# Reworked ordering of the mean hand-over on the Activation engine, with side and base weight storage and address registers rearranged

A Trainium2 kernel in raw Bass, reviewed for correctness before it was run.

## The reference

~~~python
import numpy as np
import jax
import jax.numpy as jnp
def _softmax(x, axis=-1):
    return jax.nn.softmax(x, axis=axis)
def _gelu(x):
    return jax.nn.gelu(x, approximate=True)
def _silu(x):
    return jax.nn.silu(x)
def _sigmoid(x):
    return jax.nn.sigmoid(x)
def _layernorm(x, axis=-1, eps=1e-5):
    m = jnp.mean(x, axis=axis, keepdims=True)
    v = jnp.var(x, axis=axis, keepdims=True)
    return (x - m) / jnp.sqrt(v + eps)
def _scatter_add(tgt, idx, src, axis=0):
    return tgt.at[idx].add(src)
def _segment_sum(src, seg, n):
    return jax.ops.segment_sum(src, seg, n)
kernel_name = 'mk_conv_preact_d1_conv_nchw768_4b3d23'
def setup_inputs(seed: int = 0):
    np.random.seed(seed)
    _w = jnp.asarray
    def _rec_inputs():
        import jax
        import jax.numpy as jnp
        _gk = jax.random.key(seed)
        x = -4.65e-05 + 0.9999 * jax.random.normal(jax.random.fold_in(_gk, 1), (16, 768, 64, 64), jnp.float32)
        return x
    x = _rec_inputs()
    def _L0_conv_setup():
        import jax, jax.numpy as jnp
        from jax import lax
        import numpy as np
        H = W = 64
        SCALE = 64.0
        STRIDE = 16
        CHAN_PER_POS = 16
        KSIZE = 3
        SIGMA = 0.5
        BATCH = 16
        def _init_offset_grid():
            offs = []
            n = 3
            for ih in range(-n, n + 1):
                for iw in range(-n, n + 1):
                    if ih == 0 and iw == 0:
                        continue
                    offs.append([iw * STRIDE / SCALE, ih * STRIDE / SCALE])
            return np.array(offs, dtype=np.float32)
        def _displace(x, offset):
            B, C, h, w = x.shape
            F_off = offset.shape[0]
            bind = C // F_off
            off_px = offset * SCALE
            off_int = lax.stop_gradient(jnp.round(off_px))
            sub = off_px - off_int
            dx = jnp.repeat(off_int[:, 0].astype(jnp.int32), bind)
            dy = jnp.repeat(off_int[:, 1].astype(jnp.int32), bind)
            iy = jnp.arange(h)[None, :] - dy[:, None]
            ix = jnp.arange(w)[None, :] - dx[:, None]
            vy = (iy >= 0) & (iy < h)
            vx = (ix >= 0) & (ix < w)
            iyc = jnp.clip(iy, 0, h - 1)
            ixc = jnp.clip(ix, 0, w - 1)
            ch = jnp.arange(C)
            shifted = x[:, ch[:, None, None], iyc[:, :, None], ixc[:, None, :]]
            mask = (vy[:, :, None] & vx[:, None, :]).astype(x.dtype)
            shifted = shifted * mask[None]
            r = jnp.arange(KSIZE, dtype=x.dtype) - KSIZE // 2
            fx = r[None, :]
            fy = r[:, None]
            kx = fx[None] + sub[:, 0][:, None, None]
            ky = fy[None] + sub[:, 1][:, None, None]
            kern = jnp.exp(-(kx * kx + ky * ky) / (2.0 * SIGMA * SIGMA))
            kern = kern / kern.sum(axis=(1, 2), keepdims=True)
            kern_c = jnp.repeat(kern, bind, axis=0)
            out = lax.conv_general_dilated(shifted, kern_c[:, None, :, :], window_strides=(1, 1), padding='SAME', feature_group_count=C, dimension_numbers=('NCHW', 'OIHW', 'NCHW'))
            return out
        key = jax.random.key(seed)
        k1, k2 = jax.random.split(key)
        C = 48 * CHAN_PER_POS
        x = jax.random.normal(k1, (BATCH, C, H, W), dtype=jnp.float32)
        offset = jnp.asarray(_init_offset_grid()) + 0.01 * jax.random.normal(k2, (48, 2), dtype=jnp.float32)
        return {'x': x, 'offset': offset}
    _L0_conv_all = _L0_conv_setup()
    _L0_conv_in = {k: v for k, v in _L0_conv_all.items() if k in ('offset', )}
    del _L0_conv_all
    return {
        "x": x,
        "L0_conv_offset": _L0_conv_in["offset"],
    }
def reference(x, L0_conv_offset):
    import jax
    import jax.numpy as jnp
    def _L0_conv_ref(x, offset):
        import jax, jax.numpy as jnp
        from jax import lax
        import numpy as np
        H = W = 64
        SCALE = 64.0
        STRIDE = 16
        CHAN_PER_POS = 16
        KSIZE = 3
        SIGMA = 0.5
        BATCH = 16
        def _init_offset_grid():
            offs = []
            n = 3
            for ih in range(-n, n + 1):
                for iw in range(-n, n + 1):
                    if ih == 0 and iw == 0:
                        continue
                    offs.append([iw * STRIDE / SCALE, ih * STRIDE / SCALE])
            return np.array(offs, dtype=np.float32)
        def _displace(x, offset):
            B, C, h, w = x.shape
            F_off = offset.shape[0]
            bind = C // F_off
            off_px = offset * SCALE
            off_int = lax.stop_gradient(jnp.round(off_px))
            sub = off_px - off_int
            dx = jnp.repeat(off_int[:, 0].astype(jnp.int32), bind)
            dy = jnp.repeat(off_int[:, 1].astype(jnp.int32), bind)
            iy = jnp.arange(h)[None, :] - dy[:, None]
            ix = jnp.arange(w)[None, :] - dx[:, None]
            vy = (iy >= 0) & (iy < h)
            vx = (ix >= 0) & (ix < w)
            iyc = jnp.clip(iy, 0, h - 1)
            ixc = jnp.clip(ix, 0, w - 1)
            ch = jnp.arange(C)
            shifted = x[:, ch[:, None, None], iyc[:, :, None], ixc[:, None, :]]
            mask = (vy[:, :, None] & vx[:, None, :]).astype(x.dtype)
            shifted = shifted * mask[None]
            r = jnp.arange(KSIZE, dtype=x.dtype) - KSIZE // 2
            fx = r[None, :]
            fy = r[:, None]
            kx = fx[None] + sub[:, 0][:, None, None]
            ky = fy[None] + sub[:, 1][:, None, None]
            kern = jnp.exp(-(kx * kx + ky * ky) / (2.0 * SIGMA * SIGMA))
            kern = kern / kern.sum(axis=(1, 2), keepdims=True)
            kern_c = jnp.repeat(kern, bind, axis=0)
            out = lax.conv_general_dilated(shifted, kern_c[:, None, :, :], window_strides=(1, 1), padding='SAME', feature_group_count=C, dimension_numbers=('NCHW', 'OIHW', 'NCHW'))
            return out
        return _displace(x, offset)
    def _gn(v, G=32, eps=1e-5):
        B_, C_, H_, W_ = v.shape
        g = v.reshape(B_, G, C_ // G, H_, W_)
        m = jnp.mean(g, axis=(2, 3, 4), keepdims=True)
        s = jnp.var(g, axis=(2, 3, 4), keepdims=True)
        return ((g - m) / jnp.sqrt(s + eps)).reshape(v.shape)
    def _ln_c(v, eps=1e-6):
        m = jnp.mean(v, axis=1, keepdims=True)
        s = jnp.var(v, axis=1, keepdims=True)
        return (v - m) / jnp.sqrt(s + eps)
    def _ln_t(v, eps=1e-5):
        m = jnp.mean(v, axis=-1, keepdims=True)
        s = jnp.var(v, axis=-1, keepdims=True)
        return (v - m) / jnp.sqrt(s + eps)
    def _to_tokens(v):
        B_, C_, H_, W_ = v.shape
        return v.reshape(B_, C_, H_ * W_).transpose(0, 2, 1)
    def _from_tokens(t, like):
        B_, C_, H_, W_ = like.shape
        return t.transpose(0, 2, 1).reshape(B_, C_, H_, W_)
    x = x + _L0_conv_ref(_gn(x), L0_conv_offset)
    return x
_drawn_inputs = setup_inputs
def setup_inputs(seed=0):
    import zlib
    import numpy as np
    out = dict(_drawn_inputs(seed))
    spreads = {}
    factors = {}
    for name, (base, spread) in spreads.items():
        noise = np.random.default_rng([zlib.crc32(name.encode()), seed]).standard_normal(out[name].shape)
        drawn = base * np.exp(spread * noise) if base else spread * noise
        out[name] = jnp.asarray(drawn.astype(out[name].dtype))
    for name, factor in factors.items():
        out[name] = (out[name] * factor).astype(out[name].dtype)
    return out
~~~

## The kernel before

This version failed with a data race:

~~~text
RaceCondition: Single-core race (core 0)
WRITE(small) without proper synchronization with prior op READ(small) which is Activation instruction #22, but this WRITE is only synchronized with Activation instructions through #20.
Prior Instruction I-2733 : ACT Activation out=[dt.float32@frame_set:R[Activation_tmp_2731][[8466, 128], [83, 50], [1, 64]]] in=[dt.float32@xs_set:R[Activation_tmp_2723][[41152, 128], [1, 3200]], dt.float32@small_set+11:[[54, 128], [1, 1]], 1, 0] func=ActivationFunctionType.Identity  update:S[frame_ready]++1
Current Instruction I-2787 : ACT Activation out=[dt.float32@small_set+9:[[54, 128], [1, 3]]] in=[dt.float32@small_set+6:[[54, 128], [1, 3]], 0, 1, 0] func=ActivationFunctionType.Copy  update:S[fill_mean_ready]++1
~~~

~~~python
import concourse.bass as bass
from concourse import mybir
from contextlib import ExitStack
def build(nc, x, offset, out):
    f32 = mybir.dt.float32
    i32 = mybir.dt.int32
    bf16 = mybir.dt.bfloat16
    ALU = mybir.AluOpType
    ACT = mybir.ActivationFunctionType
    P = 128
    POSITIONS, HALVES, BIND, IMAGES, H, W = x.shape
    assert BIND * IMAGES == P
    PIX = H * W
    CHANNELS = POSITIONS * BIND
    GROUPS = 32
    GROUP_CH = CHANNELS // GROUPS
    GROUP_N = GROUP_CH * PIX
    UT = 3
    HALF = P // 2
    BLOCKS = POSITIONS // UT
    UNITS = BLOCKS * HALVES
    TILES = UNITS * UT
    SLOTS = 10
    SCALE = 64.0
    EPS = 1e-5
    BANK = 512
    CHUNKS = PIX // BANK
    SIDES = [H, 50, 34, 18]
    LEAST = [0] + [H + 1 - s for s in SIDES[1:]]
    MOST = [a - 1 for a in LEAST[1:]] + [H]
    PAD = max(m + s - H for m, s in zip(MOST, SIDES))
    LEFT = PAD + 1
    PITCH = W + LEFT
    FRAME_ROWS = PAD + H + PAD + 2
    PAIRS = [(9, 4), (3, 13), (5, 0), (7, 2), (10, 14), (8, 1), (6, 11), (12, 15)]
    ORDER = [(block, half) for pair in PAIRS for half in range(HALVES) for block in pair]
    x_tiles = x.rearrange("j t c b h w -> j t (c b) (h w)")
    out_tiles = out.rearrange("j t c b h w -> j t (c b) (h w)")
    def of_tile(tiles, n):
        block, half = ORDER[n // UT]
        return tiles[block * UT + n % UT, half]
    WORDS = 4
    KIND, TO, FROM, COLUMN = range(WORDS)
    ROW_BITS = (H - SIDES[-1]).bit_length()
    ctx = ExitStack()
    with ctx:
        def sb(name, shape, dt=f32):
            return ctx.enter_context(nc.sbuf_tensor(name, shape, dt))
        def pb(name, shape, dt=f32):
            return ctx.enter_context(nc.psum_tensor(name, shape, dt))
        def sem(name):
            return ctx.enter_context(nc.semaphore(name))
        xs = sb("xs", [P, SLOTS * PIX + 2 * TILES])
        frame = sb("frame", [P, FRAME_ROWS * PITCH])
        smooth = sb("smooth", [P, PIX + 1])
        unused = sb("unused", [P, PIX], bf16)
        bands = sb("bands", [P, 2 * BIND, IMAGES])
        halves = sb("halves", [P, 2, BIND, IMAGES])
        small = sb("small", [P, 54])
        zeros = small[:, 0:1]
        eps = small[:, 1:2]
        power = small[:, 2:5]
        mean_sum = small[:, 5:6]
        neg_mean = small[:, 6:9]
        fill_mean = small[:, 9:12]
        squares = small[:, 12:15]
        var = small[:, 15:18]
        rstd0, fix, rstd = (small[:, 18 + i * UT:18 + (i + 1) * UT] for i in range(3))
        col_flat = small[:, 27:45]
        own_mean = small[:, 45:48]
        own_sum = small[:, 48:49]
        mean_64 = small[:, 49:51]
        spread = small[:, 51:53]
        last_sum = small[:, 53:54]
        col_w = col_flat.rearrange("p (u k) -> p u k", k=3)
        side_w = xs[:, SLOTS * PIX:SLOTS * PIX + 2 * TILES].rearrange("p (n k) -> p n k", k=2)
        base_w = sb("base_w", [P, POSITIONS, 3])
        words = sb("words", [P, WORDS * (TILES + 1)], i32)
        fills = sb("fills", [P, TILES], i32)
        setup = smooth[:, 0:11 * 2 * POSITIONS].rearrange("p (n f a) -> p n f a", n=11, a=2)
        off = setup[:, 0]
        whole = setup[:, 1]
        rest = setup[:, 2]
        tmp = setup[:, 3]
        norm = setup[:, 4]
        kind = setup[:, 5]
        shrink = setup[:, 6]
        e = setup[:, 7:10]
        left = setup[:, 10, :, 0]
        side = setup[:, 10, :, 1]
        TURNS = TILES // SLOTS + 1
        slot_of = smooth[:, 26 * TILES:26 * TILES + TURNS * SLOTS]
        word_of = words[:, 0:WORDS * TILES].rearrange("p (n k) -> p n k", k=WORDS)
        given = smooth[:, 21 * TILES:21 * TILES + 2 * POSITIONS].rearrange("p (f a) -> p f a", a=2)
        residues = smooth[:, 22 * TILES:22 * TILES + P].rearrange("p (b c) -> p b c", c=BIND)
        residue = smooth[:, 22 * TILES + P:22 * TILES + P + IMAGES]
        MID = BIND // 2
        sum_ps = pb("sum_ps", [P, BANK])
        mean_ps = pb("mean_ps", [P, BANK])
        var_ps = pb("var_ps", [P, UT, BANK])
        frame_v = frame[:, :].rearrange("p (r c) -> p r c", c=PITCH)
        loaded = [sem(f"loaded{s}") for s in range(SLOTS)]
        stored = [sem(f"stored{s}") for s in range(SLOTS)]
        offset_loaded = sem("offset_loaded")
        pool_step = sem("pool_step")
        pool_ready = sem("pool_ready")
        constants_ready = sem("constants_ready")
        slots_ready = sem("slots_ready")
        border_zero = sem("border_zero")
        fills_ready = sem("fills_ready")
        scalar_own_ready = sem("scalar_own_ready")
        vector_sum_ready = sem("vector_sum_ready")
        vector_own_ready = sem("vector_own_ready")
        own_ps_ready = sem("own_ps_ready")
        last_sum_ready = sem("last_sum_ready")
        mean_64_ready = sem("mean_64_ready")
        spread_ready = sem("spread_ready")
        selectors_ready = sem("selectors_ready")
        exp_args_ready = sem("exp_args_ready")
        exps_ready = sem("exps_ready")
        setup_step = sem("setup_step")
        table_ready = sem("table_ready")
        sums_ready = sem("sums_ready")
        mean_sum_ready = sem("mean_sum_ready")
        mean_ps_ready = sem("mean_ps_ready")
        neg_mean_ready = sem("neg_mean_ready")
        fill_mean_ready = sem("fill_mean_ready")
        squares_ready = sem("squares_ready")
        var_ps_ready = sem("var_ps_ready")
        var_ready = sem("var_ready")
        rstd_step = sem("rstd_step")
        col_w_ready = sem("col_w_ready")
        frame_ready = sem("frame_ready")
        half_smooth = sem("half_smooth")
        smooth_ready = sem("smooth_ready")
        centre_added = sem("centre_added")
        above_added = sem("above_added")
        tile_done = sem("tile_done")
        block = ctx.enter_context(nc.Block())
        def slot_px(n, a=0, b=PIX):
            s = n % SLOTS
            return xs[:, s * PIX + a:s * PIX + b]
        def choose(engine, value, low, high, emit, scale=1):
            if high - low == 1:
                emit(low)
                return
            middle = (low + high) // 2
            with engine.If(value < middle * scale):
                choose(engine, value, low, middle, emit, scale)
            with engine.Else():
                choose(engine, value, middle, high, emit, scale)
        @block.sync
        def _(sp):
            sp.dma_start(given[:, :, :], offset.partition_broadcast(P)).then_inc(offset_loaded, 16)
            def load(n):
                if n >= SLOTS:
                    sp.wait_ge(stored[n % SLOTS], 16 * (n // SLOTS))
                sp.dma_start(slot_px(n), of_tile(x_tiles, n)).then_inc(loaded[n % SLOTS], 16)
            def store(n):
                sp.wait_ge(tile_done, n + 2)
                sp.dma_start(of_tile(out_tiles, n), slot_px(n)).then_inc(stored[n % SLOTS], 16)
            for n in range(SLOTS):
                load(n)
            EARLY = [(), (0, 1), (), (2,), (3,), (4, 5)]
            AGAIN = [(-1,), (0,), (1,), (), (2, 3), (4,)]
            next_load = SLOTS
            for n in range(TILES):
                store(n)
                for i in (EARLY if n < len(EARLY) else AGAIN)[n % len(EARLY)]:
                    m = n - n % len(EARLY) + i + SLOTS
                    if next_load <= m < TILES:
                        for k in range(next_load, m + 1):
                            load(k)
                        next_load = m + 1
            for k in range(next_load, TILES):
                load(k)
            for s in range(SLOTS):
                sp.wait_ge(stored[s], 16 * len(range(s, TILES, SLOTS)))
        @block.gpsimd
        def _(pool):
            V = nc.gpsimd
            V.memset(zeros, 0.0)
            V.memset(eps, EPS).then_inc(constants_ready, 1)
            V.memset(residues[:, :, :], 0.0).then_inc(pool_step, 1)
            V.memset(bands[:, :, :], 0.0)
            V.memset(halves[:, :, :, :], 0.0)
            pool.wait_ge(pool_step, 1)
            V.affine_select(out=residues[:, :, :], in_=residues[:, :, :], compare_op=ALU.not_equal, fill=1.0, base=0,
                            pattern=[[-1, IMAGES], [-IMAGES, BIND]], channel_multiplier=1).then_inc(pool_ready, 1)
            V.memset(power, -0.5)
            for s in range(SLOTS):
                V.memset(slot_of.rearrange("p (n s) -> p n s", s=SLOTS)[:, :, s], float(s * PIX))
            for i in range(2 * UT):
                V.memset(word_of[:, :, COLUMN].rearrange("p (u i) -> p u i", i=2 * UT)[:, :, i], 3 * i)
            V.memset(words[:, WORDS * TILES:], 0).then_inc(slots_ready, 1)
            pool.wait_ge(table_ready, 1)
            STEPS = 1 + 2 * UT
            def weights(u):
                now = u % 2
                pool.wait_ge(var_ready, u + 1)
                V.tensor_tensor(rstd0, var, power, ALU.pow).then_inc(rstd_step, 1)
                pool.wait_ge(rstd_step, STEPS * u + 1)
                for i in range(UT):
                    column = slice(i, i + 1)
                    V.tensor_scalar(fix[:, column], var[:, column], rstd0[:, column], rstd0[:, column],
                                    ALU.mult, ALU.mult).then_inc(rstd_step, 1)
                    pool.wait_ge(rstd_step, STEPS * u + 2 * i + 2)
                    V.tensor_scalar(rstd[:, column], fix[:, column], -0.5, 1.5,
                                    ALU.mult, ALU.add).then_inc(rstd_step, 1)
                    pool.wait_ge(rstd_step, STEPS * u + 2 * i + 3)
                    if u >= 2 and i == 0:
                        pool.wait_ge(tile_done, UT * (u - 1) + 1)
                    position = u // (2 * HALVES) * 2 * UT + (u * UT + i) % (2 * UT)
                    V.tensor_scalar(col_w[:, now * UT + i, :], base_w[:, position, :], rstd0[:, column],
                                    rstd[:, column], ALU.mult, ALU.mult).then_inc(col_w_ready, 1)
            for u in range(UNITS):
                weights(u)
        @block.tensor
        def _(pe):
            pe.wait_ge(selectors_ready, 1)
            by_band = bands[:, :, :].rearrange("p c b -> p (c b)")
            by_half = halves[:, :, :, :].rearrange("p h c b -> p (h c b)")
            SECOND, ALL, FIRST = by_band[:, 0:P], by_band[:, HALF:HALF + P], by_band[:, P:2 * P]
            OF_FIRST, SAME, OF_SECOND = by_half[:, 0:P], by_half[:, HALF:HALF + P], by_half[:, P:2 * P]
            def sums(u, tiles, chunks=range(CHUNKS)):
                if u >= 2 and 0 in tiles:
                    pe.wait_ge(mean_sum_ready, u - 1)
                for i in tiles:
                    n = u * UT + i
                    pe.wait_ge(loaded[n % SLOTS], 16 * (n // SLOTS + 1))
                    for c in chunks:
                        last = nc.tensor.matmul(sum_ps[:, :], (FIRST, SAME, SECOND)[i],
                                                slot_px(n, c * BANK, (c + 1) * BANK),
                                                start=(i == 0 and c == 0), stop=(i == UT - 1 and c == CHUNKS - 1))
                    if i == UT - 1:
                        last.then_inc(sums_ready, 1)
            def last_sums():
                pe.wait_ge(last_sum_ready, 1)
                nc.tensor.matmul(sum_ps[:, 0:1], SECOND, last_sum, start=False, stop=True).then_inc(sums_ready, 1)
            def means(u):
                pe.wait_ge(mean_sum_ready, u)
                if u >= 2:
                    pe.wait_ge(neg_mean_ready, u)
                nc.tensor.matmul(mean_ps[:, 0:1], OF_FIRST, mean_sum, start=True, stop=True)
                nc.tensor.matmul(mean_ps[:, 1:2], SAME, mean_sum, start=True, stop=True)
                nc.tensor.matmul(mean_ps[:, 2:3], OF_SECOND, mean_sum, start=True, stop=True).then_inc(mean_ps_ready, 1)
            def first_means():
                first, middle, last = (own_mean[:, i:i + 1] for i in range(UT))
                pe.wait_ge(scalar_own_ready, 1)
                nc.tensor.matmul(var_ps[:, 0, 0:1], ALL, first, start=True, stop=False)
                nc.tensor.matmul(var_ps[:, 1, 0:1], FIRST, first, start=True, stop=False)
                pe.wait_ge(scalar_own_ready, 2)
                nc.tensor.matmul(var_ps[:, 0, 0:1], OF_FIRST, middle, start=False, stop=True)
                nc.tensor.matmul(var_ps[:, 1, 0:1], SAME, middle, start=False, stop=False)
                nc.tensor.matmul(var_ps[:, 2, 0:1], OF_SECOND, middle, start=True, stop=False)
                pe.wait_ge(vector_own_ready, 1)
                nc.tensor.matmul(var_ps[:, 1, 0:1], SECOND, last, start=False, stop=True)
                nc.tensor.matmul(var_ps[:, 2, 0:1], ALL, last, start=False, stop=True).then_inc(own_ps_ready, 1)
            def first_variances():
                pe.wait_ge(neg_mean_ready, 1)
                pe.wait_ge(spread_ready, 2)
                pe.wait_ge(squares_ready, 2)
                first, middle, last = (squares[:, i:i + 1] for i in range(UT))
                first_spread, middle_spread = (spread[:, i:i + 1] for i in range(2))
                nc.tensor.matmul(var_ps[:, 0, 0:1], ALL, first, start=True, stop=False)
                nc.tensor.matmul(var_ps[:, 0, 0:1], ALL, first_spread, start=False, stop=False)
                nc.tensor.matmul(var_ps[:, 0, 0:1], OF_FIRST, middle, start=False, stop=False)
                nc.tensor.matmul(var_ps[:, 0, 0:1], OF_FIRST, middle_spread, start=False, stop=True)
                nc.tensor.matmul(var_ps[:, 1, 0:1], FIRST, first, start=True, stop=False)
                nc.tensor.matmul(var_ps[:, 1, 0:1], FIRST, first_spread, start=False, stop=False)
                nc.tensor.matmul(var_ps[:, 1, 0:1], SAME, middle, start=False, stop=False)
                nc.tensor.matmul(var_ps[:, 1, 0:1], SAME, middle_spread, start=False, stop=False)
                nc.tensor.matmul(var_ps[:, 2, 0:1], OF_SECOND, middle, start=True, stop=False)
                nc.tensor.matmul(var_ps[:, 2, 0:1], OF_SECOND, middle_spread, start=False, stop=False)
                pe.wait_ge(squares_ready, UT)
                nc.tensor.matmul(var_ps[:, 1, 0:1], SECOND, last, start=False, stop=True)
                nc.tensor.matmul(var_ps[:, 2, 0:1], ALL, last, start=False, stop=True).then_inc(var_ps_ready, 1)
            def variances(u):
                first, middle, last = (squares[:, i:i + 1] for i in range(UT))
                pe.wait_ge(var_ready, u)
                pe.wait_ge(squares_ready, UT * u + 1)
                nc.tensor.matmul(var_ps[:, 0, 0:1], ALL, first, start=True, stop=False)
                nc.tensor.matmul(var_ps[:, 1, 0:1], FIRST, first, start=True, stop=False)
                pe.wait_ge(squares_ready, UT * u + 2)
                nc.tensor.matmul(var_ps[:, 0, 0:1], OF_FIRST, middle, start=False, stop=True)
                nc.tensor.matmul(var_ps[:, 1, 0:1], SAME, middle, start=False, stop=False)
                nc.tensor.matmul(var_ps[:, 2, 0:1], OF_SECOND, middle, start=True, stop=False)
                pe.wait_ge(squares_ready, UT * u + 3)
                nc.tensor.matmul(var_ps[:, 1, 0:1], SECOND, last, start=False, stop=True)
                nc.tensor.matmul(var_ps[:, 2, 0:1], ALL, last, start=False, stop=True).then_inc(var_ps_ready, 1)
            first_means()
            for u in range(UNITS):
                if not u:
                    sums(u + 1, range(1), range(5))
                    first_variances()
                    sums(u + 1, range(1), range(5, CHUNKS))
                    sums(u + 1, range(1, UT - 1))
                    last_sums()
                    means(u + 1)
                elif u + 1 < UNITS:
                    early = UT if u % 2 else UT - 1
                    sums(u + 1, range(early))
                    variances(u)
                    sums(u + 1, range(early, UT))
                    means(u + 1)
                else:
                    variances(u)
        @block.scalar
        def _(act):
            act.wait_ge(constants_ready, 1)
            beside = frame_v[:, PAD:PAD + H, 0:LEFT]
            above = frame[:, 0:PAD * PITCH]
            below = frame[:, (PAD + H) * PITCH:]
            for border in (beside, above, below):
                nc.scalar.activation(border, zeros.unsqueeze(1).to_broadcast(border.shape) if border is beside
                                     else zeros.to_broadcast(border.shape), ACT.Copy).then_inc(border_zero, 1)
            entry = act.alloc_register("entry")
            slot = act.alloc_register("slot")
            def load_fill(n):
                act.reg_load(entry, fills[0:1, bass.ds(n, 1)])
            def fill_frame(u, i, last=False):
                word = act.snap(entry, min_val=0, max_val=(len(SIDES) << ROW_BITS) - 1)
                row = word & (1 << ROW_BITS) - 1
                rows_kind = act.snap(word >> ROW_BITS)
                base = act.snap(slot, min_val=0, max_val=(SLOTS - 1) * PIX)
                source = act.snap(base + row * W)
                target = act.snap(row * PITCH + PAD * PITCH)
                first = isinstance(u, int) and u == 0 and i == 0
                done = None if first else act.snap(u * UT + i)
                def emit(k):
                    rows = SIDES[k]
                    a = source.with_bounds(min_val=0, max_val=(SLOTS - 1) * PIX + (H - rows) * W)
                    b = target.with_bounds(min_val=PAD * PITCH, max_val=(PAD + H - rows) * PITCH)
                    if not first:
                        act.wait_ge(smooth_ready, done)
                    nc.scalar.activation(
                        frame[:, bass.ds(b, rows * PITCH)].rearrange("p (r c) -> p r c", c=PITCH)[:, :, LEFT:LEFT + W],
                        xs[:, bass.ds(a, rows * W)].rearrange("p (r c) -> p r c", c=W),
                        ACT.Identity, bias=fill_mean[:, i:i + 1]).then_inc(frame_ready, 1)
                choose(act, rows_kind, 0, len(SIDES), emit)
                if not last:
                    load_fill(u * UT + i + 1)
                    act.reg_mov(slot, (base + PIX) % (SLOTS * PIX))
            def own_means(i):
                act.wait_ge(loaded[i], 16)
                if i:
                    act.wait_ge(squares_ready, i)
                nc.scalar.activation(unused[:, :], slot_px(i), ACT.Copy, scale=-1.0 / PIX,
                                     accum_out=own_mean[:, i:i + 1]).then_inc(scalar_own_ready, 1)
            def square_own(i):
                act.wait_ge(scalar_own_ready, i + 1)
                nc.scalar.activation(unused[:, :], slot_px(i), ACT.Square, bias=own_mean[:, i:i + 1],
                                     accum_out=squares[:, i:i + 1]).then_inc(squares_ready, 1)
            def first_means():
                act.wait_ge(own_ps_ready, 1)
                nc.scalar.activation(neg_mean, var_ps[:, :, 0], ACT.Copy,
                                     scale=1.0 / GROUP_CH).then_inc(neg_mean_ready, 1)
                nc.scalar.activation(fill_mean, var_ps[:, :, 0], ACT.Copy,
                                     scale=1.0 / GROUP_CH).then_inc(fill_mean_ready, 1)
                nc.scalar.activation(mean_64, var_ps[:, 0:2, 0], ACT.Copy,
                                     scale=64.0 / GROUP_CH).then_inc(mean_64_ready, 1)
                act.wait_ge(neg_mean_ready, 1)
                act.wait_ge(fill_mean_ready, 1)
                act.wait_ge(mean_64_ready, 1)
            def sum_last():
                n = 2 * UT - 1
                act.wait_ge(loaded[n], 16)
                act.wait_ge(squares_ready, UT)
                nc.scalar.activation(unused[:, :], slot_px(n), ACT.Copy, accum_out=last_sum).then_inc(last_sum_ready, 1)
            def first_spread(i):
                nc.scalar.activation(spread[:, i:i + 1], own_mean[:, i:i + 1], ACT.Square, scale=-64.0,
                                     bias=mean_64[:, i:i + 1]).then_inc(spread_ready, 1)
            def sum_means(u):
                act.wait_ge(sums_ready, u)
                nc.scalar.activation(sum_ps[:, :], sum_ps[:, :], ACT.Copy, scale=-1.0 / (GROUP_N * IMAGES),
                                     accum_out=mean_sum).then_inc(mean_sum_ready, 1)
            def means(u):
                act.wait_ge(mean_ps_ready, u)
                nc.scalar.activation(neg_mean, mean_ps[:, 0:UT], ACT.Copy).then_inc(neg_mean_ready, 1)
                act.wait_ge(neg_mean_ready, u + 1)
            def means_to_fill(u):
                nc.scalar.activation(fill_mean, neg_mean, ACT.Copy).then_inc(fill_mean_ready, 1)
                act.wait_ge(fill_mean_ready, u + 1)
            def square(u, i):
                n = u * UT + i
                act.wait_ge(squares_ready, n)
                nc.scalar.activation(unused[:, :], xs[:, bass.ds(n % SLOTS * PIX, PIX)], ACT.Square,
                                     bias=neg_mean[:, i:i + 1],
                                     accum_out=squares[:, i:i + 1]).then_inc(squares_ready, 1)
            def variances(u, first=False):
                act.wait_ge(var_ps_ready, u + 1)
                if not first:
                    act.wait_ge(col_w_ready, UT * u)
                nc.scalar.activation(var, var_ps[:, :, 0], ACT.Identity, bias=eps,
                                     scale=1.0 / GROUP_N).then_inc(var_ready, 1)
            def unit_of(u, large, ahead=True, first=False, near_end=False):
                fill_frame(u, 0)
                if first:
                    for i in range(2):
                        first_spread(i)
                    square(u, UT - 1)
                if ahead and not large:
                    sum_means(u + 1)
                variances(u, first)
                if first:
                    sum_last()
                    fill_frame(u, 1)
                    sum_means(u + 1)
                    means(u + 1)
                    act.wait_ge(last_sum_ready, 1)
                    square(u + 1, 0)
                    fill_frame(u, 2)
                    means_to_fill(u + 1)
                    square(u + 1, 1)
                    square(u + 1, 2)
                    return
                if near_end:
                    fill_frame(u, 1)
                    fill_frame(u, 2)
                    sum_means(u + 1)
                    means(u + 1)
                    means_to_fill(u + 1)
                    for i in range(UT):
                        square(u + 1, i)
                    return
                if large:
                    fill_frame(u, 1)
                    sum_means(u + 1)
                    means(u + 1)
                    square(u + 1, 0)
                    square(u + 1, 1)
                elif ahead:
                    means(u + 1)
                    square(u + 1, 0)
                    fill_frame(u, 1)
                    square(u + 1, 1)
                else:
                    fill_frame(u, 1)
                fill_frame(u, 2, last=not ahead)
                if ahead:
                    means_to_fill(u + 1)
                    square(u + 1, 2)
            own_means(0)
            act.wait_ge(exp_args_ready, 1)
            nc.scalar.activation(e[:, :, :, :], e[:, :, :, :], ACT.Exp, scale=-2.0).then_inc(exps_ready, 1)
            square_own(0)
            own_means(1)
            square_own(1)
            act.reg_mov(slot, 0)
            act.wait_ge(fills_ready, 1)
            load_fill(0)
            first_means()
            act.wait_ge(border_zero, 3)
            unit_of(0, large=True, first=True)
            act.addr_align(256, max_nops=0)
            with act.Fori(0, UNITS // 2 - 2) as pair:
                unit_of(act.snap(2 * pair + 1), large=False)
                unit_of(act.snap(2 * pair + 2), large=True)
            unit_of(UNITS - 3, large=False)
            unit_of(UNITS - 2, large=True, near_end=True)
            unit_of(UNITS - 1, large=False, ahead=False)
        @block.vector
        def _(dve):
            steps = [0]
            def chained(ins):
                steps[0] += 1
                ins.then_inc(setup_step, 1)
                dve.wait_ge(setup_step, steps[0])
            V = nc.vector
            dve.wait_ge(pool_ready, 1)
            chained(V.tensor_reduce(residue, residues[:, :, :], mybir.AxisListType.X, ALU.add))
            V.tensor_copy(bands[:, MID:MID + BIND, :], residue.unsqueeze(1).to_broadcast([P, BIND, IMAGES]))
            V.tensor_copy(halves[0:HALF, 0], residue[0:HALF].unsqueeze(1).to_broadcast([HALF, BIND, IMAGES]))
            chained(V.tensor_copy(halves[HALF:P, 1], residue[HALF:P].unsqueeze(1).to_broadcast([HALF, BIND, IMAGES])))
            V.engine_nop().then_inc(selectors_ready, 1)
            dve.wait_ge(offset_loaded, 16)
            for b, at in enumerate(block for pair in PAIRS for block in pair):
                last = V.tensor_copy(off[:, b * UT:(b + 1) * UT, :], given[:, at * UT:(at + 1) * UT, :])
            chained(last)
            def by_tile(table):
                return table.rearrange("p (j h t) -> p j h t", h=HALVES, t=2 * UT)
            def for_halves(column):
                return column.rearrange("p (j t) -> p j t", t=2 * UT).unsqueeze(2).to_broadcast(
                    [P, len(PAIRS), HALVES, 2 * UT])
            FAR, ROUNDER = 1024.0, 1.5 * 2.0 ** 23
            chained(V.tensor_scalar(off[:, :, :], off[:, :, :], SCALE, FAR, ALU.mult, ALU.min))
            chained(V.tensor_scalar(off[:, :, :], off[:, :, :], -FAR, None, ALU.max))
            chained(V.tensor_scalar(whole[:, :, :], off[:, :, :], ROUNDER, None, ALU.add))
            chained(V.tensor_scalar(whole[:, :, :], whole[:, :, :], ROUNDER, None, ALU.subtract))
            chained(V.tensor_tensor(rest[:, :, :], off[:, :, :], whole[:, :, :], ALU.subtract))
            chained(V.tensor_scalar(left, whole[:, :, 0], 0.0, None, ALU.is_lt))
            chained(V.tensor_scalar(side, left, -2.0, 1.0, ALU.mult, ALU.add))
            chained(V.tensor_tensor(rest[:, :, 0], rest[:, :, 0], side, ALU.mult))
            for k in range(3):
                chained(V.tensor_scalar(tmp[:, :, :], rest[:, :, :], float(k - 1), None, ALU.add))
                last = V.tensor_tensor(e[:, k], tmp[:, :, :], tmp[:, :, :], ALU.mult)
                if k < 2:
                    chained(last)
            last.then_inc(exp_args_ready, 1)
            chained(V.tensor_scalar(whole[:, :, :], whole[:, :, :], float(H), -float(H), ALU.min, ALU.max))
            size_d, below = tmp, norm
            chained(V.scalar_tensor_tensor(size_d[:, :, :], whole[:, :, :], -1.0, whole[:, :, :],
                                           ALU.mult, ALU.max))
            for n, least in enumerate(LEAST[1:]):
                step = float(SIDES[n] - SIDES[n + 1])
                to = kind if n == 0 else below
                chained(V.tensor_scalar(to[:, :, :], size_d[:, :, :], float(least), None, ALU.is_ge))
                if n == 0:
                    chained(V.tensor_scalar(shrink[:, :, :], to[:, :, :], step, None, ALU.mult))
                else:
                    chained(V.tensor_tensor(kind[:, :, :], kind[:, :, :], to[:, :, :], ALU.add))
                    chained(V.scalar_tensor_tensor(shrink[:, :, :], to[:, :, :], step, shrink[:, :, :],
                                                   ALU.mult, ALU.add))
            positive, window, code, start, first_row = below, size_d, off, rest, shrink
            chained(V.tensor_scalar(positive[:, :, :], whole[:, :, :], 0.0, None, ALU.is_gt))
            chained(V.tensor_tensor(start[:, :, :], shrink[:, :, :], positive[:, :, :], ALU.mult))
            chained(V.tensor_tensor(window[:, :, :], start[:, :, :], whole[:, :, :], ALU.subtract))
            chained(V.tensor_tensor(first_row[:, :, :], shrink[:, :, :], start[:, :, :], ALU.subtract))
            chained(V.scalar_tensor_tensor(code[:, :, 0], kind[:, :, 1], float(1 << ROW_BITS), first_row[:, :, 1],
                                           ALU.mult, ALU.add))
            chained(V.tensor_copy(by_tile(fills[:, :]), for_halves(code[:, :, 0])))
            V.engine_nop().then_inc(fills_ready, 1)
            chained(V.scalar_tensor_tensor(code[:, :, 0], kind[:, :, 1], float(len(SIDES)), kind[:, :, 0],
                                           ALU.mult, ALU.add))
            chained(V.tensor_scalar(code[:, :, 0], code[:, :, 0], -2.0, float(2 * (len(SIDES) ** 2 - 1)),
                                    ALU.mult, ALU.add))
            chained(V.tensor_tensor(by_tile(word_of[:, :, KIND]), for_halves(code[:, :, 0]), for_halves(left),
                                    ALU.add))
            chained(V.scalar_tensor_tensor(code[:, :, 1], start[:, :, 1], float(W), start[:, :, 0],
                                           ALU.mult, ALU.add))
            chained(V.scalar_tensor_tensor(code[:, :, 0], window[:, :, 1], float(PITCH), window[:, :, 0],
                                           ALU.mult, ALU.add))
            chained(V.tensor_scalar(by_tile(word_of[:, :, FROM]), for_halves(code[:, :, 0]),
                                    float(PAD * PITCH + LEFT), None, ALU.add))
            dve.wait_ge(slots_ready, 1)
            chained(V.tensor_tensor(by_tile(word_of[:, :, TO]), for_halves(code[:, :, 1]),
                                    by_tile(slot_of[:, 0:TILES]), ALU.add))
            dve.wait_ge(exps_ready, 1)
            chained(V.tensor_tensor(norm[:, :, :], e[:, 0], e[:, 1], ALU.add))
            chained(V.tensor_tensor(norm[:, :, :], norm[:, :, :], e[:, 2], ALU.add))
            chained(V.reciprocal(norm[:, :, :], norm[:, :, :]))
            chained(V.reciprocal(tmp[:, :, 0], e[:, 1, :, 0]))
            for k in range(2):
                chained(V.tensor_tensor(by_tile(side_w[:, :, k]), for_halves(e[:, 2 * k, :, 0]),
                                        for_halves(tmp[:, :, 0]), ALU.mult))
            chained(V.tensor_tensor(tmp[:, :, 0], e[:, 1, :, 0], norm[:, :, 0], ALU.mult))
            chained(V.tensor_tensor(tmp[:, :, 0], tmp[:, :, 0], norm[:, :, 1], ALU.mult))
            for k in range(3):
                last = V.tensor_tensor(base_w[:, :, k], e[:, k, :, 1], tmp[:, :, 0], ALU.mult)
            steps[0] += 1
            last.then_inc(setup_step, 1)
            dve.wait_ge(setup_step, steps[0])
            V.engine_nop().then_inc(table_ready, 1)
            dve.wait_ge(loaded[UT - 1], 16)
            V.tensor_reduce(own_sum, slot_px(UT - 1), mybir.AxisListType.X, ALU.add).then_inc(vector_sum_ready, 1)
            dve.wait_ge(vector_sum_ready, 1)
            V.tensor_scalar(own_mean[:, UT - 1:UT], own_sum, -1.0 / PIX, None, ALU.mult).then_inc(vector_own_ready, 1)
            V.engine_nop().then_inc(tile_done, 1)
            next_tile = [dve.alloc_register(name) for name in ("next_kind", "next_to", "next_from", "next_column")]
            done_count = dve.alloc_register("done_count")
            def smooth_tile(rows, cols, src, beside, behind, turn, dst, n, done, weights):
                under = xs[:, bass.ds(dst, rows * W)]
                def frame_window(at, cols):
                    v = frame[:, bass.ds(at, rows * PITCH)]
                    return v.rearrange("p (r c) -> p r c", c=PITCH)[:, :, 0:cols]
                def x_window(a, b):
                    return under.rearrange("p (r c) -> p r c", c=W)[:, a:b, 0:cols]
                sm = smooth[:, 0:rows * cols].rearrange("p (r c) -> p r c", c=cols)
                part = smooth[:, bass.ds(turn, rows * cols)].rearrange("p (r c) -> p r c", c=cols)[:, :, 0:cols - 1]
                dve.wait_ge(frame_ready, done)
                V.scalar_tensor_tensor(sm, frame_window(beside, cols), side_w[:, bass.ds(n, 1), 0], frame_window(src, cols),
                                       ALU.mult, ALU.add
                                       ).wait_op(tile_done, done_count, "sem-ge").then_inc(half_smooth, 1)
                dve.reg_load(next_tile, words[0:1, bass.ds(done * WORDS, WORDS)])
                V.scalar_tensor_tensor(part, frame_window(behind, cols - 1), side_w[:, bass.ds(n, 1), 1], part,
                                       ALU.mult, ALU.add
                                       ).wait_op(half_smooth, done_count, "sem-ge").then_inc(smooth_ready, 1)
                dve.wait_ge(col_w_ready, done)
                V.scalar_tensor_tensor(x_window(0, rows), sm, col_flat[:, bass.ds(weights + 1, 1)], x_window(0, rows),
                                       ALU.mult, ALU.add
                                       ).wait_op(smooth_ready, done_count, "sem-ge").then_inc(centre_added, 1)
                V.scalar_tensor_tensor(x_window(1, rows), sm[:, 0:rows - 1], col_flat[:, bass.ds(weights, 1)],
                                       x_window(1, rows), ALU.mult, ALU.add
                                       ).wait_op(centre_added, done_count, "sem-ge").then_inc(above_added, 1)
                V.scalar_tensor_tensor(x_window(0, rows - 1), sm[:, 1:rows], col_flat[:, bass.ds(weights + 2, 1)],
                                       x_window(0, rows - 1), ALU.mult, ALU.add
                                       ).wait_op(above_added, done_count, "sem-ge").then_inc(tile_done, 1)
            def tile_of(n):
                dve.reg_mov(done_count, n + 1)
                done = dve.snap(done_count, min_val=1, max_val=TILES)
                kind_of = dve.snap(next_tile[KIND], min_val=0, max_val=2 * len(SIDES) ** 2 - 1)
                turn = dve.snap(kind_of & 1, min_val=0, max_val=1)
                dst = dve.snap(next_tile[TO], min_val=0, max_val=SLOTS * PIX)
                src = dve.snap(next_tile[FROM], min_val=1, max_val=FRAME_ROWS * PITCH)
                beside = dve.snap(src + 2 * turn - 1)
                behind = dve.snap(src + 1 - turn)
                weights = dve.snap(next_tile[COLUMN], min_val=0, max_val=(2 * UT - 1) * 3)
                def emit(code):
                    ky, kx = divmod(len(SIDES) ** 2 - 1 - code, len(SIDES))
                    rows, cols = SIDES[ky], SIDES[kx]
                    most = (PAD + MOST[ky]) * PITCH + LEFT + MOST[kx]
                    smooth_tile(rows, cols, src.with_bounds(min_val=1, max_val=most),
                                beside.with_bounds(min_val=0, max_val=most + 1),
                                behind.with_bounds(min_val=1, max_val=most + 1), turn,
                                dst.with_bounds(min_val=0, max_val=(SLOTS - 1) * PIX + (H - rows) * W + W - cols),
                                n, done, weights)
                choose(dve, kind_of, 0, len(SIDES) ** 2, emit, 2)
            dve.reg_load(next_tile, words[0:1, 0:WORDS])
            dve.addr_align(256, max_nops=0)
            with dve.Fori(0, TILES) as n:
                tile_of(n)
def kernel(x, L0_conv_offset):
    import numpy as np
    import concourse.bacc as bacc
    from concourse.bass_utils import run_bass_kernel_spmd
    BATCH, CHANNELS, H, W = x.shape
    POSITIONS = L0_conv_offset.shape[0]
    BIND = CHANNELS // POSITIONS
    IMAGES = 128 // BIND
    HALVES = BATCH // IMAGES
    laid = np.asarray(x).reshape(HALVES, IMAGES, POSITIONS, BIND, H, W).transpose(2, 0, 3, 1, 4, 5)
    nc = bacc.Bacc("TRN2", target_bir_lowering=False, num_devices=1, dynamic_dma_scratch_size=1024)
    arrays = {"x_dram": np.ascontiguousarray(laid), "offset_dram": np.ascontiguousarray(L0_conv_offset)}
    aps = [nc.dram_tensor(name, a.shape, mybir.dt.from_np(a.dtype), kind="ExternalInput").ap()
           for name, a in arrays.items()]
    out = nc.dram_tensor("out_dram", laid.shape, mybir.dt.float32, kind="ExternalOutput").ap()
    build(nc, *aps, out)
    r = run_bass_kernel_spmd(nc, [arrays], core_ids=[0])
    back = r.results[0]["out_dram"].reshape(laid.shape).transpose(1, 3, 0, 2, 4, 5)
    return np.ascontiguousarray(back).reshape(BATCH, CHANNELS, H, W)
~~~

## The change

The change orders the rewrite of `fill_mean` behind the three frame fills that read it. It also moves the waits that ended `means` and `means_to_fill` from right after the producer to `square(u, 0)` and `fill_frame(u, 0)`, so the Activation engine stalls less. The side weights become two dense per-tile tables, and the base weights take their place in the tail of `xs`. Window addresses go through explicitly allocated registers that are snapped where they are used.

~~~diff
--- before.py
+++ after.py
@@ -49,9 +49,9 @@
         def pb(name, shape, dt=f32):
             return ctx.enter_context(nc.psum_tensor(name, shape, dt))
         def sem(name):
             return ctx.enter_context(nc.semaphore(name))
-        xs = sb("xs", [P, SLOTS * PIX + 2 * TILES])
+        xs = sb("xs", [P, SLOTS * PIX + 3 * POSITIONS])
         frame = sb("frame", [P, FRAME_ROWS * PITCH])
         smooth = sb("smooth", [P, PIX + 1])
         unused = sb("unused", [P, PIX], bf16)
         bands = sb("bands", [P, 2 * BIND, IMAGES])
@@ -72,10 +72,10 @@
         mean_64 = small[:, 49:51]
         spread = small[:, 51:53]
         last_sum = small[:, 53:54]
         col_w = col_flat.rearrange("p (u k) -> p u k", k=3)
-        side_w = xs[:, SLOTS * PIX:SLOTS * PIX + 2 * TILES].rearrange("p (n k) -> p n k", k=2)
-        base_w = sb("base_w", [P, POSITIONS, 3])
+        base_w = xs[:, SLOTS * PIX:].rearrange("p (n k) -> p n k", k=3)
+        side_w = [sb(f"side_w{k}", [P, TILES]) for k in range(2)]
         words = sb("words", [P, WORDS * (TILES + 1)], i32)
         fills = sb("fills", [P, TILES], i32)
         setup = smooth[:, 0:11 * 2 * POSITIONS].rearrange("p (n f a) -> p n f a", n=11, a=2)
         off = setup[:, 0]
@@ -315,25 +315,28 @@
                 nc.scalar.activation(border, zeros.unsqueeze(1).to_broadcast(border.shape) if border is beside
                                      else zeros.to_broadcast(border.shape), ACT.Copy).then_inc(border_zero, 1)
             entry = act.alloc_register("entry")
             slot = act.alloc_register("slot")
+            copy_from, copy_to, frames = (act.alloc_register(name) for name in ("copy_from", "copy_to", "frames"))
             def load_fill(n):
                 act.reg_load(entry, fills[0:1, bass.ds(n, 1)])
             def fill_frame(u, i, last=False):
                 word = act.snap(entry, min_val=0, max_val=(len(SIDES) << ROW_BITS) - 1)
                 row = word & (1 << ROW_BITS) - 1
                 rows_kind = act.snap(word >> ROW_BITS)
                 base = act.snap(slot, min_val=0, max_val=(SLOTS - 1) * PIX)
-                source = act.snap(base + row * W)
-                target = act.snap(row * PITCH + PAD * PITCH)
                 first = isinstance(u, int) and u == 0 and i == 0
-                done = None if first else act.snap(u * UT + i)
+                act.reg_mov(frames, u * UT + i)
+                act.reg_mov(copy_from, base + row * W)
+                act.reg_mov(copy_to, row * PITCH + PAD * PITCH)
+                if i == 0:
+                    act.wait_ge(fill_mean_ready, u + 1)
                 def emit(k):
                     rows = SIDES[k]
-                    a = source.with_bounds(min_val=0, max_val=(SLOTS - 1) * PIX + (H - rows) * W)
-                    b = target.with_bounds(min_val=PAD * PITCH, max_val=(PAD + H - rows) * PITCH)
+                    a = act.snap(copy_from, min_val=0, max_val=(SLOTS - 1) * PIX + (H - rows) * W)
+                    b = act.snap(copy_to, min_val=PAD * PITCH, max_val=(PAD + H - rows) * PITCH)
                     if not first:
-                        act.wait_ge(smooth_ready, done)
+                        act.wait_ge(smooth_ready, act.snap(frames, min_val=1, max_val=TILES))
                     nc.scalar.activation(
                         frame[:, bass.ds(b, rows * PITCH)].rearrange("p (r c) -> p r c", c=PITCH)[:, :, LEFT:LEFT + W],
                         xs[:, bass.ds(a, rows * W)].rearrange("p (r c) -> p r c", c=W),
                         ACT.Identity, bias=fill_mean[:, i:i + 1]).then_inc(frame_ready, 1)
@@ -374,17 +377,20 @@
                 act.wait_ge(sums_ready, u)
                 nc.scalar.activation(sum_ps[:, :], sum_ps[:, :], ACT.Copy, scale=-1.0 / (GROUP_N * IMAGES),
                                      accum_out=mean_sum).then_inc(mean_sum_ready, 1)
             def means(u):
+                act.wait_ge(squares_ready, u * UT)
                 act.wait_ge(mean_ps_ready, u)
                 nc.scalar.activation(neg_mean, mean_ps[:, 0:UT], ACT.Copy).then_inc(neg_mean_ready, 1)
-                act.wait_ge(neg_mean_ready, u + 1)
             def means_to_fill(u):
+                act.wait_ge(frame_ready, u * UT)
                 nc.scalar.activation(fill_mean, neg_mean, ACT.Copy).then_inc(fill_mean_ready, 1)
-                act.wait_ge(fill_mean_ready, u + 1)
             def square(u, i):
                 n = u * UT + i
-                act.wait_ge(squares_ready, n)
+                if i:
+                    act.wait_ge(squares_ready, n)
+                else:
+                    act.wait_ge(neg_mean_ready, u + 1)
                 nc.scalar.activation(unused[:, :], xs[:, bass.ds(n % SLOTS * PIX, PIX)], ACT.Square,
                                      bias=neg_mean[:, i:i + 1],
                                      accum_out=squares[:, i:i + 1]).then_inc(squares_ready, 1)
             def variances(u, first=False):
@@ -540,9 +546,9 @@
             chained(V.tensor_tensor(norm[:, :, :], norm[:, :, :], e[:, 2], ALU.add))
             chained(V.reciprocal(norm[:, :, :], norm[:, :, :]))
             chained(V.reciprocal(tmp[:, :, 0], e[:, 1, :, 0]))
             for k in range(2):
-                chained(V.tensor_tensor(by_tile(side_w[:, :, k]), for_halves(e[:, 2 * k, :, 0]),
+                chained(V.tensor_tensor(by_tile(side_w[k][:, :]), for_halves(e[:, 2 * k, :, 0]),
                                         for_halves(tmp[:, :, 0]), ALU.mult))
             chained(V.tensor_tensor(tmp[:, :, 0], e[:, 1, :, 0], norm[:, :, 0], ALU.mult))
             chained(V.tensor_tensor(tmp[:, :, 0], tmp[:, :, 0], norm[:, :, 1], ALU.mult))
             for k in range(3):
@@ -557,8 +563,9 @@
             V.tensor_scalar(own_mean[:, UT - 1:UT], own_sum, -1.0 / PIX, None, ALU.mult).then_inc(vector_own_ready, 1)
             V.engine_nop().then_inc(tile_done, 1)
             next_tile = [dve.alloc_register(name) for name in ("next_kind", "next_to", "next_from", "next_column")]
             done_count = dve.alloc_register("done_count")
+            at_turn, at_beside, at_behind = (dve.alloc_register(name) for name in ("turn", "beside", "behind"))
             def smooth_tile(rows, cols, src, beside, behind, turn, dst, n, done, weights):
                 under = xs[:, bass.ds(dst, rows * W)]
                 def frame_window(at, cols):
                     v = frame[:, bass.ds(at, rows * PITCH)]
@@ -567,13 +574,13 @@
                     return under.rearrange("p (r c) -> p r c", c=W)[:, a:b, 0:cols]
                 sm = smooth[:, 0:rows * cols].rearrange("p (r c) -> p r c", c=cols)
                 part = smooth[:, bass.ds(turn, rows * cols)].rearrange("p (r c) -> p r c", c=cols)[:, :, 0:cols - 1]
                 dve.wait_ge(frame_ready, done)
-                V.scalar_tensor_tensor(sm, frame_window(beside, cols), side_w[:, bass.ds(n, 1), 0], frame_window(src, cols),
+                V.scalar_tensor_tensor(sm, frame_window(beside, cols), side_w[0][:, bass.ds(n, 1)], frame_window(src, cols),
                                        ALU.mult, ALU.add
                                        ).wait_op(tile_done, done_count, "sem-ge").then_inc(half_smooth, 1)
                 dve.reg_load(next_tile, words[0:1, bass.ds(done * WORDS, WORDS)])
-                V.scalar_tensor_tensor(part, frame_window(behind, cols - 1), side_w[:, bass.ds(n, 1), 1], part,
+                V.scalar_tensor_tensor(part, frame_window(behind, cols - 1), side_w[1][:, bass.ds(n, 1)], part,
                                        ALU.mult, ALU.add
                                        ).wait_op(half_smooth, done_count, "sem-ge").then_inc(smooth_ready, 1)
                 dve.wait_ge(col_w_ready, done)
                 V.scalar_tensor_tensor(x_window(0, rows), sm, col_flat[:, bass.ds(weights + 1, 1)], x_window(0, rows),
@@ -588,13 +595,16 @@
             def tile_of(n):
                 dve.reg_mov(done_count, n + 1)
                 done = dve.snap(done_count, min_val=1, max_val=TILES)
                 kind_of = dve.snap(next_tile[KIND], min_val=0, max_val=2 * len(SIDES) ** 2 - 1)
-                turn = dve.snap(kind_of & 1, min_val=0, max_val=1)
+                dve.reg_mov(at_turn, kind_of & 1)
+                turn = dve.snap(at_turn, min_val=0, max_val=1)
                 dst = dve.snap(next_tile[TO], min_val=0, max_val=SLOTS * PIX)
                 src = dve.snap(next_tile[FROM], min_val=1, max_val=FRAME_ROWS * PITCH)
-                beside = dve.snap(src + 2 * turn - 1)
-                behind = dve.snap(src + 1 - turn)
+                dve.reg_mov(at_behind, src + 1 - turn)
+                dve.reg_mov(at_beside, src + 2 * turn - 1)
+                beside = dve.snap(at_beside, min_val=0, max_val=FRAME_ROWS * PITCH)
+                behind = dve.snap(at_behind, min_val=0, max_val=FRAME_ROWS * PITCH)
                 weights = dve.snap(next_tile[COLUMN], min_val=0, max_val=(2 * UT - 1) * 3)
                 def emit(code):
                     ky, kx = divmod(len(SIDES) ** 2 - 1 - code, len(SIDES))
                     rows, cols = SIDES[ky], SIDES[kx]
~~~

## The check

The check is the build for the chip, then a run in the instruction-level simulator with its race detector on. The run must end, and the outputs must be finite and agree with the reference within bounds. The ways it can end:

A. it passes
B. a data race: two accesses to the same memory (SBUF, PSUM or DRAM) that nothing orders, a PSUM bank conflict among them
C. a semaphore race: a wait that different increments can meet, or an increment or clear that is not ordered with a wait and can change what the wait sees
D. deadlock or hang: instructions wait on each other for ever, whether the build finds the cycle, the simulator stops, or the run times out
E. NaN or inf turns up in an output or on the way
F. wrong values: finite, but they differ from the reference by more than the check allows
G. a read of memory that was never written or still holds another tile's data, or an access out of bounds
H. the build refuses the kernel: no space, an operand or instruction that the hardware rules do not allow, or a check of the builder such as low-precision accumulation
I. the chip stops the program with an error

## The review, before the run

**`fill_mean` (small 9:12), the reported race.** The readers are the three `fill_frame(u, i)` activations and the writer is `means_to_fill(u+1)`. The writer now does `act.wait_ge(frame_ready, u * UT)`, which is 3(u+1) for the next unit. In every branch all three fills of unit u are issued before it, so the write after read is closed and the wait can be met. Read after write is closed by `act.wait_ge(fill_mean_ready, u + 1)` at i == 0: `first_means` makes the count 1 and `means_to_fill(1)` makes it 2.

**`neg_mean` (small 6:9), rewrite.** `means(u+1)` overwrites it. Its readers are `square(u, *)` and `means_to_fill(u)`. The new `act.wait_ge(squares_ready, u * UT)` covers the squares: for u+1 = 1 it needs 3, from two own squares and `square(0, 2)`. The fill copy is covered by the `fill_mean_ready` wait in `fill_frame(u, 0)`.

**`neg_mean`, read after write.** `means` no longer ends with `act.wait_ge(neg_mean_ready, u + 1)`. That wait now sits only in `square(u, 0)`. Each order must therefore place `square(u+1, 0)` between `means(u+1)` and `means_to_fill(u+1)`:
- First unit: `means`, `square(u + 1, 0)`, `fill_frame(u, 2)`, `means_to_fill`. Safe.
- Loop, large: `means`, squares 0 and 1, fill 2, `means_to_fill`. Safe.
- Loop, small: `means`, square 0, fill 1, square 1, fill 2, `means_to_fill`. Safe.
- `near_end` (u = UNITS - 2 = 30): fill 1, fill 2, `sum_means(31)`, `means(31)`, `means_to_fill(31)`, then the squares. No wait on `neg_mean_ready` lies between the write of `neg_mean` and its read.

In the last case the only wait in between is `frame_ready >= 93`. That count is reached by `fill_frame(30, 2)`, which was issued before `means(31)`. Through `mean_ps_ready` the engine knows that `sum_means(31)` finished, but nothing it has waited on covers `means(31)` itself. The detector counts two activations on one engine as unordered without a wait or an explicit drain between them. The earlier report was exactly such a pair ("only synchronized with Activation instructions through #20"). This place deserves the least trust.

**`unused` and `squares`.** `square(u+1, 0)` dropped its `squares_ready` wait, but `means(u+1)` has just waited for the same count. `sum_last` also writes `unused`, and `last_sum_ready` is waited on before `square(1, 0)`. PE's reads of `squares` are behind `var_ps_ready` in `variances(u)`.

**Semaphore counts.** Each of `frame_ready`, `squares_ready`, `neg_mean_ready` and `fill_mean_ready` has one incrementing engine. Each new wait asks for increments already issued earlier on the same engine, so no cycle appears.

**Frame buffer.** `frames` holds u*UT+i and the wait on `smooth_ready` is the same as before. `part` waits on `half_smooth`, so both frame reads end before the next fill.

**Pool.** `rstd0` is rewritten after `var_ready`, which follows `col_w_ready >= UT*u`. `col_w` reuse waits for `tile_done >= UT*(u-1)+1`, which matches the initial nop increment.

**Storage.** `xs` shrinks by 48 floats, `base_w` (144 floats) moves into its tail, and the two side tables take 192. The net change is zero bytes per partition. Slot accesses are bounded by SLOTS*PIX, so none reaches the tail. `base_w` is written before `table_ready` and read by Pool after it. `by_tile(side_w[k][:, :])` splits 96 as 8 by 2 by 6.

**Registers.** `reg_mov` with an expression and `snap` with bounds both appeared in the earlier code. `copy_from`, `copy_to`, `at_beside` and `at_behind` are written before each snap and not rewritten until the next fill or tile. The address formulas are unchanged.

**Numerics.** The arithmetic is untouched.

Chances: A 5%, B 88%, C 1%, D 1%, E 0.5%, F 1.5%, G 1%, H 1.5%, I 0.5%.

Forecast: B

## The result

The version failed with a data race.

~~~text
RaceCondition: Single-core race (core 0)
READ(small) without proper synchronization with prior op WRITE(small) which is Activation instruction #321, but this READ is only synchronized with Activation instructions through #320.
Prior Instruction I-4214 : ACT Activation wait:S[mean_ps_ready]>=31 out=[dt.float32@small_set+6:[[54, 128], [1, 3]]] in=[dt.float32@mean_ps_set:[[512, 128], [1, 3]], 0, 1, 0] func=ActivationFunctionType.Copy  update:S[neg_mean_ready]++1
Current Instruction I-4216 : ACT Activation wait:S[frame_ready]>=93 out=[dt.float32@small_set+9:[[54, 128], [1, 3]]] in=[dt.float32@small_set+6:[[54, 128], [1, 3]], 0, 1, 0] func=ActivationFunctionType.Copy  update:S[fill_mean_ready]++1
~~~

## The repair

A later version passed the same check. Against the failing version:

~~~diff
--- before.py
+++ after.py
@@ -382,6 +382,7 @@
                 act.wait_ge(mean_ps_ready, u)
                 nc.scalar.activation(neg_mean, mean_ps[:, 0:UT], ACT.Copy).then_inc(neg_mean_ready, 1)
             def means_to_fill(u):
+                act.wait_ge(neg_mean_ready, u + 1)
                 act.wait_ge(frame_ready, u * UT)
                 nc.scalar.activation(fill_mean, neg_mean, ACT.Copy).then_inc(fill_mean_ready, 1)
             def square(u, i):
~~~

## Why

**The fault.** `means(u)` used to end with `act.wait_ge(neg_mean_ready, u + 1)`. The change deleted that line and put the wait into `square`, for i == 0 only. It was left to each caller to run `square(u + 1, 0)` before `means_to_fill(u + 1)`, which reads `neg_mean` (small 6:9) into `fill_mean` (small 9:12).

Three of the four orders do so: the first unit and both loop orders. The `near_end` branch does not. It runs `fill_frame(u, 1)`, `fill_frame(u, 2)`, `sum_means(u + 1)`, `means(u + 1)`, `means_to_fill(u + 1)`, and only then the squares.

**The numbers.** BLOCKS is 16 and HALVES is 2, so UNITS is 32. `unit_of(UNITS - 2, large=True, near_end=True)` is unit 30, and its successor is unit 31. The message's `mean_ps_ready]>=31` is the wait of `means(31)`, and `frame_ready]>=93` is 31 * 3, the wait of `means_to_fill(31)`.

The Activation numbers count out as follows:
- The three borders and the own-mean, Exp and own-square instructions are #1 to #8. The three of `first_means` are #9 to #11.
- Unit 0 has 14 instructions, #12 to #25. This agrees with the earlier report, where the read at #22 is the frame fill, here `fill_frame(0, 2)`.
- Units 1 to 29 have 10 each, which ends at #315.
- Unit 30 runs fill 0 (#316), `variances` (#317), fill 1 (#318), fill 2 (#319), `sum_means(31)` (#320) and `means(31)` (#321).

So #321 is the write of `neg_mean`. `mean_ps_ready` reaches 31 only after PE has seen `mean_sum_ready`, which #320 increments. That is why the engine is synchronized through #320. `frame_ready` reaches 93 with #319, which is older still. Nothing waited on before I-4216 depends on #321, and the detector reports the pair.

The detector reported nothing for the earlier units, where `square(u + 1, 0)` waits on `neg_mean_ready` before the copy.

**The repair.** `means_to_fill` now begins with `act.wait_ge(neg_mean_ready, u + 1)`. `first_means` raises the semaphore to 1 and each `means(u)` adds one, so `means(31)` brings it to 32, which is the awaited value. The awaited increment belongs to the producing activation, so the read starts after the write has completed. This cures the ordering and does not merely quiet the checker. In the other three orders the line repeats a wait already passed. It cannot deadlock, since the increment comes from an earlier instruction on the same engine.

The line `act.wait_ge(frame_ready, u * UT)` settles the other hazard, the overwrite of `fill_mean` while fills still read it. It was already right, and it does not cover this read.

**What has nothing to do with it.** The move of `base_w` and `side_w`, and the registers `copy_from`, `copy_to`, `frames`, `at_turn`, `at_beside` and `at_behind`, play no part. The repaired version differs by the one line and passes, so they hold no further failure that this check finds.

**Not settled.** No run shows what value the unordered read would have returned.

## On a chip

It could do harm: a stale read would put unit 30's negative mean into `fill_mean`, and the last unit's frames would be filled with the wrong mean. The Trainium skill's page "VectorE: DVE Perf Modes" reports same-engine reads after writes going stale without a semaphore, including a ScalarE accumulator output used as the next op's scale. A plain ScalarE output read as the next activation's input is not measured there, so harm in this exact case is possible but not shown.

## The review in hindsight

The review was right in both letter and place. The deciding step was to turn the deleted wait into a condition on every caller: "Each order must therefore place `square(u+1, 0)` between `means(u+1)` and `means_to_fill(u+1)`". Listing the four orders then left only `near_end`.

It also worked out what the remaining waits cover. It saw that `frame_ready >= 93` is reached by a fill issued before `means(31)`, and that `mean_ps_ready` proves only `sum_means(31)`. The tool's "through #320" is that second statement.

The phrase "exactly such a pair" holds as the review used it: two activations on one engine that no semaphore orders. The earlier report was a write after a read, while this is a read after a write. What carries over is that the detector asks for a wait or an explicit drain between two activations that touch the same bytes when at least one of them writes, and the argument needed no more than that.

## What to carry to other kernels

When a wait moves from a producer to its consumers, list every reader of the buffer and every branch's order, and check that each reader still has the wait in front of it. A special last-iteration branch may order the same calls differently from the loop.

For each wait that remains, name the instruction whose increment satisfies it: if that instruction is older than the write, the wait does not cover the write. In both reports here the race detector did not accept program order on the Activation engine in place of a semaphore.
